# A change to a kernel

A Trainium2 kernel in raw Bass. Each change is traced through the code before it is run; then its result is given, and at the end why.

## The inputs

The reference program's inputs, by name, type and shape:

~~~text
x: float32 [12500, 64]
src: int32 [212500]
dst: int32 [212500]
edge_attr_32: float32 [212500, 32]
edge_type_200: int32 [212500]
L0_gnn_r: float32 [200, 64]
L0_gnn_W: float32 [64, 64]
L1_gnn_W1: float32 [64, 160]
L1_gnn_b1: float32 [64]
L1_gnn_W2: float32 [64, 64]
L1_gnn_b2: float32 [64]
L1_gnn_w_ih: float32 [192, 64]
L1_gnn_w_hh: float32 [192, 64]
L1_gnn_b_ih: float32 [192]
L1_gnn_b_hh: float32 [192]
L2_gnn_W1: float32 [64, 128]
L2_gnn_b1: float32 [128]
L2_gnn_W2: float32 [128, 64]
L2_gnn_b2: float32 [64]
L2_gnn_eps: float32 [1]
L3_gnn_W_l: float32 [64, 64]
L3_gnn_b_l: float32 [64]
L3_gnn_W_r: float32 [64, 64]
~~~

## The kernel

This version passes the check below. Parts that the changes do not touch are left out, as marked.

~~~python
from contextlib import ExitStack
import concourse.bass as bass
from concourse import mybir
ALU = mybir.AluOpType
ACT = mybir.ActivationFunctionType
AX_X = mybir.AxisListType.X
F32 = mybir.dt.float32
BF16 = mybir.dt.bfloat16
I32 = mybir.dt.int32
P = 128
N_NODES = 12500
N_EDGES = 212500
F = 64
# ... lines 14 to 16 left out
NP = J * P
# ... lines 18 to 22 left out
K = 8
ST = K * P
SUPERS = -(-N_EDGES // ST)
# ... lines 26 to 31 left out
ROW = F + 1
SHARE = 4
SHARE_LOG = 2
GT = 4
SPAN_GROUPS = GT * P
SPAN_ROWS = SHARE * SPAN_GROUPS
SPANS = -(-(-(-(EP + (SHARE - 1) * JU * P) // SPAN_ROWS)) // 4) * 4
# ... lines 39 to 42 left out
PACK = 2 * P
W = 80
# ... lines 45 to 47 left out
RING = 4
TURNS = SUPERS // RING
# ... lines 50 to 56 left out
def need(eng, sem, value):
    if not (isinstance(value, int) and value <= 0):
        eng.wait_ge(sem, value)
def first_then_loop(eng, n):
    yield 0
    with eng.Fori(1, n) as i:
        yield i
def first_loop_last(eng, n):
    yield 0
    with eng.Fori(1, n - 1) as i:
        yield i
    yield n - 1
def tiles_of(s):
    return LAST_TILES if isinstance(s, int) and s == SUPERS - 1 else K
def gnn_kernel(nc, x_in, src_steps, src_rows, src_cols, dst_cols, edge_t, w0bd, w1ab, w1c, w2x, wihx, whx,
               w21, b21, w22, b22, eps_in, wl3, wr3b, out):
    with ExitStack() as ctx:
        def sb(c, name, shape, dt=F32):
            return c.enter_context(nc.sbuf_tensor(name, shape, dt))
        def psum(c, name, shape, dt=F32):
            return c.enter_context(nc.psum_tensor(name, shape, dt))
        def lasting_sem(name):
            return ctx.enter_context(nc.semaphore(name))
        stage_sems = []
        def sem(name):
            stage_sems.append(nc.alloc_semaphore(name=name))
            return stage_sems[-1]
# ... lines 84 to 87 left out
        u_tab = nc.dram_tensor("u_tab", [NP, F], F32).ap()
        dinv_tab = nc.dram_tensor("dinv_tab", [J, P], F32).ap()
# ... lines 90 to 111 left out
        iotab = sb(ctx, "iotab", [P, P], BF16)
        pidx = sb(ctx, "pidx", [P, 1])
        at_row = sb(ctx, "at_row", [P, 2])
        minus_pidx = sb(ctx, "minus_pidx", [P, 1])
        zero_t = sb(ctx, "zero_t", [P, P])
# ... lines 117 to 128 left out
        def hold(eng, semaphore, value):
            if not (isinstance(value, int) and value <= 0):
                eng.wait_ge(semaphore, value)
                eng.sem_inc(passed, 1)
# ... lines 133 to 190 left out
        with ExitStack() as ph:
# ... lines 192 to 251 left out
            with nc.Block() as block:
# ... lines 253 to 298 left out
                def _(act):
# ... lines 300 to 307 left out
                    nc.scalar.activation(w2x_sb[0:F, F + 1:F + 2], w2x_sb[0:F, F:F + 1], ACT.Copy,
                                         scale=-1.0).then_inc(b2_negated, 1)
# ... lines 310 to 316 left out
                    for j in range(J):
                        nc.scalar.activation(h_nm[:, j, :], x_nm[:, j, :], ACT.Identity,
                                             bias=stat[:, 1, j:j + 1]).then_inc(x_centered, 1)
# ... lines 320 to 327 left out
                    nc.scalar.activation(stat[:, 3, :], stat[:, 2, :], ACT.Sqrt, scale=1.0 / F,
                                         bias=eps_c[:, 0:1]).then_inc(x_rooted, 1)
                    act.wait_ge(rstd_ready, 1)
                    for j in range(J):
                        nc.scalar.activation(h_nm[:, j, :], h_nm[:, j, :], ACT.Relu,
                                             scale=stat[:, 4, j:j + 1]).then_inc(x_scaled, 1)
# ... lines 334 to 338 left out
                def _(dve):
# ... lines 340 to 346 left out
                    def codes(tiles):
                        step(dve.tensor_scalar(code_i[:, 0, tiles], cols_i[:, 0, tiles], P - 1, None, ALU.bitwise_and))
                        step(dve.tensor_scalar(code_i[:, 1, tiles], cols_i[:, 0, tiles], 7, None, ALU.arith_shift_right))
                        settled()
                        dve.tensor_copy(src_lo[:, tiles], code_i[:, 0, tiles]).then_inc(his_coded, 1)
                        dve.tensor_copy(hi_b[:, tiles], code_i[:, 1, tiles]).then_inc(his_coded, 1)
                        settled()
                    def one_hots(low, high):
# ... lines 355 to 465 left out
                def _(pe):
                    def count(low, high):
# ... lines 468 to 479 left out
                    pe.matmul(ps_deg[:, 0:J], identb[:, :], zero_b[:, 0:J], start=True, stop=False,
                              skip_group_check=True)
# ... lines 482 to 506 left out
        def window_parts_of(s, eng, table=meta):
            word = eng.value_load(table[0:1, bass.ds(s, 1)], min_val=0, max_val=BASE_MAX * PACK + PACK - 1)
            return word // PACK, word % PACK
        def window_parts(i, b, eng, table=meta):
            return window_parts_of(2 * i + b, eng, table)
        def before(eng, s):
            return eng.value_load(cumx[0:1, bass.ds(s, 1)], min_val=0, max_val=SUPERS * PACK)
        def further(eng, base, w):
            return nc.s_assert_within(base + (w + 1) * W, 0, BASE_MAX, skip_runtime_bounds_check_because=
                                      "windows end with the one that holds the greatest destination")
        end_stage()
        with ExitStack() as ph:
            rel = sb(ph, "rel", [P, 2, K])
            relb = sb(ph, "relb", [P, 2, K], BF16)
# ... lines 521 to 528 stand in the diff
            one_lo = sb(ph, "one_lo0", [P, 2, K, P], BF16)
            one_hi = sb(ph, "one_hi0", [P, 2, K, JU], BF16)
            dup = sb(ph, "dup", [P, 2, K, P], BF16)
            next_at = sb(ph, "next_at", [P, 2, JU])
            picked = sb(ph, "picked", [P, 2, K // 2, JU])
            at_f = sb(ph, "at_f", [P, 2, K // 2])
            row_at = sb(ph, "row_at", [P, RING, K], I32)
            msg = sb(ph, "msg", [P, RING, K, ROW])
            ps_dst = psum(ph, "ps_dst", [P, K, P])
            ps_msg = psum(ph, "ps_msg", [P, 2, K, F])
# ... lines 539 to 550 stand in the diff
                                         "at_summed", "at_ready", "cleared"))
            CODED = K + 2
            with nc.Block() as block:
                @block.sync
                def _(sp):
                    dinv_of = dinv_tab.rearrange("j (p a) -> (j p) a", a=1)
                    sp.dma_start(lo_row[:, 0, :], lo_tab[0:1, :].to_broadcast([P, ST])).then_inc(lo_in[0], 16)
                    sp.wait_ge(table_stored, 16 * CHUNKS)
                    sp.wait_ge(dinv_stored, 16)
                    for i in first_then_loop(sp, TURNS):
                        for r in range(RING):
# ... lines 562 to 570 stand in the diff
                                         ).then_inc(lo_in[1 - b], 16)
                            with sp.If(more > 0):
                                seen = before(sp, s)
# ... lines 574 to 582 stand in the diff
                        sp.wait_ge(lo_in[b], 16 * (SUPERS // 2 + (b == 0)))
                @block.vector
                def _(dve):
                    def relate(b, s):
                        need(dve, dst_spread, s - 1)
                        dve.tensor_scalar(rel[:, b, :], dstf[:, bass.ds(s * K, K)], base_all[:, bass.ds(s, 1)], -1.0,
                                          ALU.subtract, ALU.max).then_inc(rel_f, 1)
                        dve.wait_ge(rel_f, s + 1)
                        dve.tensor_scalar(relb[:, b, :], rel[:, b, :], float(P), None, ALU.min).then_inc(rel_ready, 1)
                    def codes(b, s, loaded):
                        tiles = bass.ds(s * K, K)
                        need(dve, at_done, K * (s - 1))
                        need(dve, at_read, 2 * (s - 1))
                        dve.tensor_tensor(one_lo[:, b, :, :], ps_const[:, 1:2, :].to_broadcast([P, K, P]),
                                          lo_f[:, tiles, None].to_broadcast([P, K, P]), ALU.is_equal).then_inc(coded, 1)
                        dve.tensor_tensor(one_hi[:, b, :, :], ps_const[:, 1:2, 0:JU].to_broadcast([P, K, JU]),
                                          hi_f[:, tiles, None].to_broadcast([P, K, JU]), ALU.is_equal).then_inc(coded, 1)
                        hold(dve, lo_in[b], loaded)
                        for k in range(K):
                            dve.scalar_tensor_tensor(out=dup[:, b, k, :], in0=lo_row[:, b, k * P:(k + 1) * P],
                                                     scalar=lo_f[:, bass.ds(s * K + k, 1)], in1=ps_const[:, 0, :],
                                                     op0=ALU.is_equal, op1=ALU.mult).then_inc(coded, 1)
                    def places(i, r, h):
# ... lines 606 to 608 left out
                        dve.tensor_tensor(picked[:, h, :, :], ps_at[:, h, :, 0:JU],
                                          one_hi[:, r % 2, K // 2 * h:K // 2 * (h + 1), :], ALU.mult).then_inc(at_read, 1)
# ... lines 611 to 613 left out
                        hold(dve, sent[r], LANDED * i)
                        hold(dve, at_summed, 2 * s + h + 1)
                        dve.tensor_copy(row_at[:, r, K // 2 * h:K // 2 * (h + 1)], at_f[:, h, :]).then_inc(at_ready, 1)
# ... lines 617 to 639 stand in the diff
                                dve.drain()
                                with dve.Fori(0, more) as w:
                                    hold(dve, dstx_spread, seen + w + 1)
                                    dve.tensor_scalar(relx[:, :], relx[:, :], -float(W), None, ALU.add)
                                    dve.drain()
                                    dve.tensor_scalar(relxb[:, :], relx[:, :], -1.0, float(P), ALU.max,
                                                      ALU.min).then_inc(relx_ready, 1)
                                    hold(dve, msg_main, s + 1)
# ... lines 648 to 654 stand in the diff
                def _(pe):
                    def spread(b, s):
                        need(pe, hot_ready, s)
                        pe.wait_ge(rel_ready, s + 1)
                        for k in range(K):
# ... lines 660 to 677 stand in the diff
                    pe.sem_inc(msgx_done, 1)
# ... lines 679 to 701 stand in the diff
                                        last = pe.matmul(ps_dst[:, k, :], relxb[:, k:k + 1].to_broadcast([P, P]),
                                                         identb[:, :], start=True, stop=True)
                                    last.then_inc(dstx_spread, 1)
# ... lines 705 to 716 stand in the diff
                        hold(act, next_added, t + 1)
                        hold(act, at_done, t - 1)
                        nc.scalar.activation(next_at[:, k % 2, :], ps_next[:, 0:JU], ACT.Copy).then_inc(next_kept, 1)
                    def square_lo(b, s, h, loaded):
                        hold(act, lo_in[b], loaded)
                        hold(act, lo_turned, 2 * s + h - 1)
                        nc.scalar.activation(lo_sq[:, h, :], lo_row[:, b, h * (ST // 2):(h + 1) * (ST // 2)], ACT.Square,
                                             bias=minus_pidx[:, 0:1]).then_inc(lo_squared, 1)
                    def turn_lo(b, s, h):
                        hold(act, lo_squared, 2 * s + h + 1)
                        hold(act, at_done, K * (s - 1))
                        nc.scalar.activation(lo_t[:, b, h * (K // 2):(h + 1) * (K // 2), :].rearrange("p k e -> p (k e)"),
                                             lo_sq[:, h, :], ACT.Relu, bias=1.0, scale=-1.0).then_inc(lo_turned, 1)
# ... lines 730 to 733 left out
                    for i in first_then_loop(act, TURNS):
                        for r in range(RING):
# ... lines 736 to 740 left out
                                    square_lo(1 - b, s + 1, k // 2, 32 * i + 16 * ((r + 1) // 2 + 1))
                                if k in (1, 3):
                                    turn_lo(1 - b, s + 1, k // 2)
# ... lines 744 to 750 stand in the diff
                    for i in first_loop_last(pool, TURNS):
                        for r in range(RING):
                            s = RING * i + r
                            hold(pool, msg_copied, 2 * s + 2)
# ... lines 755 to 760 left out
                    for r in range(RING):
                        pool.wait_ge(sent[r], LANDED * TURNS - 16 * (K - LAST_TILES) * (r == RING - 1))
        end_stage()
        early.close()
        with ExitStack() as ph:
            SPAN_TURNS = SPANS // RING
            landed_rows = sb(ph, "landed_rows", [P, RING, GT, SHARE, ROW])
            pairs = sb(ph, "pairs", [P, 2, GT, 2, F])
            shares_of = sb(ph, "shares_of", [P, 2, GT, F])
            hot = sb(ph, "hot0", [P, 2, GT, P])
            heads = sb(ph, "heads", [1, SPANS + 1])
            head_rows = sb(ph, "head_rows", [1, 2, SPANS])
# ... lines 773 to 788 stand in the diff
                return word // PACK2, word % PACK2
            with nc.Block() as block:
                @block.sync
                def _(sp):
                    first_rows = sorted_tab.rearrange("(a s r) f -> a s (r f)", a=1, r=SPAN_ROWS)
                    sp.dma_start(heads[:, 0:SPANS, None], first_rows[:, :, F:ROW], allow_slow_non_contiguous=True).then_inc(heads_in, 16)
                    for i in first_then_loop(sp, SPAN_TURNS):
# ... lines 796 to 802 stand in the diff
                                         .rearrange("(p n) f -> p (n f)", p=P)).then_inc(landed[r], 16)
                @block.gpsimd
                def _(pool):
                    for i in first_then_loop(pool, SPAN_TURNS):
                        for r in range(RING):
                            s = RING * i + r
                            b = r % 2
                            hold(pool, seg_main, s - 1)
                            hold(pool, seg_past, s - 1)
                            hold(pool, paired, s + 1)
                            pool.tensor_tensor(shares_of[:, b, :, :], pairs[:, b, :, 0, :], pairs[:, b, :, 1, :],
                                               ALU.add).then_inc(grouped, 1)
                @block.vector
                def _(dve):
                    def one_hots(r, base):
                        return dve.scalar_tensor_tensor(
                            out=hot[:, r % 2, :, :], in0=ps_iota[:, 0:1, :].to_broadcast([P, GT, P]), scalar=base,
                            in1=landed_rows[:, r, :, 0, F:ROW].to_broadcast([P, GT, P]), op0=ALU.add, op1=ALU.is_equal)
                    def accumulate(r, s):
                        b = r % 2
                        base, more = span_parts(s, dve)
# ... lines 824 to 826 left out
                        dve.tensor_tensor(cols, cols, ps_seg[0:F, b, 0, :], ALU.add).then_inc(acc_done, 1)
                        with dve.If(more > 0):
                            hold(dve, acc_done, s + 1)
                            dve.tensor_copy(base_x[:, :], span_base[:, bass.ds(s, 1)])
                            dve.drain()
                            with dve.Fori(0, more) as w:
                                dve.tensor_scalar(base_x[:, :], base_x[:, :], float(P), None, ALU.add)
                                dve.drain()
                                one_hots(r, base_x[:, 0:1]).then_inc(segx_hot, 1)
                                dve.drain()
                                seen = dve.value_load(more_r[0:1, 0, bass.ds(s, 1)], min_val=0, max_val=SPANS * PACK2)
                                hold(dve, segx_done, seen + w + 1)
                                far = acc_t[0:F, bass.ds(nc.s_assert_within(
                                    base + (w + 1) * P, 0, BASE_MAX, skip_runtime_bounds_check_because=
                                    "spans end with the window that holds the greatest source"), P)]
                                dve.tensor_tensor(far, far, ps_seg[0:F, b, 0, :], ALU.add)
                                dve.drain()
                        dve.sem_inc(sums_past, 1)
                    dve.tensor_copy(ps_iota[:, 0, :], iotab[:, :]).then_inc(iota_set, 1)
                    dve.memset(one_row[:, :], 1.0).then_inc(one_set, 1)
                    dve.memset(heads[:, SPANS:SPANS + 1], float(PAD_NODE)).then_inc(tail_set, 1)
                    dve.wait_ge(iota_set, 1)
                    dve.wait_ge(tail_set, 1)
                    dve.wait_ge(heads_in, 16)
                    dve.tensor_tensor(more_r[:, 0, :], heads[:, 1:SPANS + 1], heads[:, 0:SPANS],
                                      ALU.subtract).then_inc(meta_step, 1)
                    dve.wait_ge(meta_step, 1)
                    dve.tensor_scalar(more_r[:, 1, :], more_r[:, 0, :], 7, None, ALU.arith_shift_right).then_inc(meta_step, 1)
                    dve.wait_ge(meta_step, 2)
                    dve.tensor_copy(head_rows[:, 0, :], more_r[:, 1, :]).then_inc(meta_step, 1)
                    dve.wait_ge(meta_step, 3)
                    dve.scalar_tensor_tensor(out=span_meta[:, :], in0=heads[:, 0:SPANS], scalar=float(PACK2),
                                             in1=head_rows[:, 0, :], op0=ALU.mult, op1=ALU.add).then_inc(meta_step, 1)
                    dve.tensor_tensor_scan(head_rows[:, 1, :], head_rows[:, 0, :], head_rows[:, 0, :], 0.0, ALU.add,
                                           ALU.bypass).then_inc(meta_step, 1)
                    dve.wait_ge(meta_step, 5)
                    dve.tensor_tensor(more_r[:, 0, :], head_rows[:, 1, :], head_rows[:, 0, :],
                                      ALU.subtract).then_inc(meta_step, 1)
                    dve.wait_ge(base_spread, 1)
                    dve.tensor_copy(span_base[:, :], ps_base[:, 0:SPANS + 1]).then_inc(base_kept, 1)
                    dve.wait_ge(base_kept, 1)
                    dve.wait_ge(meta_step, 6)
                    for i in first_then_loop(dve, SPAN_TURNS):
                        for r in range(RING):
                            s = RING * i + r
                            hold(dve, grouped, s - 1)
# ... lines 873 to 883 stand in the diff
                        for k in range(GT):
                            last = pe.matmul(ps_seg[0:F, b, 0, :], shares_of[:, b, k, :], hot[:, b, k, :], start=(k == 0),
                                             stop=(k == GT - 1))
                        return last
                    def further_products(b, s):
                        base, more = span_parts(s, pe)
                        with pe.If(more > 0):
                            seen = pe.value_load(more_r[0:1, 0, bass.ds(s, 1)], min_val=0, max_val=SPANS * PACK2)
                            with pe.Fori(0, more) as w:
                                hold(pe, segx_hot, seen + w + 1)
                                products(b).then_inc(segx_done, 1)
                            pe.drain()
                        pe.sem_inc(seg_past, 1)
                    pe.wait_ge(one_set, 1)
                    pe.wait_ge(tail_set, 1)
                    pe.wait_ge(heads_in, 16)
                    pe.matmul(ps_base[:, 0:SPANS + 1], one_row[:, :], heads[:, :], start=True,
                              stop=True).then_inc(base_spread, 1)
                    pe.wait_ge(meta_step, 6)
# ... lines 903 to 915 stand in the diff
            AB = 2
            LAG = 13
            ends = (7, 14, 20, GROUPS)
# ... lines 919 to 925 left out
            out_ready, upd_ready, x_updated = (sem(f"n0_{n}") for n in ("out_ready", "upd_ready", "x_updated"))
            turned, turned_copied, ab_done, ab_copied = (
                sem(f"n0_{n}") for n in ("turned", "turned_copied", "ab_done", "ab_copied"))
            ab_out = [sem(f"n0_ab_out{b}") for b in range(3)]
            def chunk_of(g):
                return sum(g >= e for e in ends)
            with nc.Block() as block:
                @block.sync
                def _(sp):
                    for g in range(GROUPS):
                        sp.wait_ge(ab_copied, g + 1)
                        for end, tab in enumerate((a_tab, b_tab)):
                            rows_of = tab[g * GN:(g + 1) * GN, :].rearrange("(j p) f -> p j f", p=P)
                            sp.dma_start(rows_of, ab[:, g % 3, end, :, :]).then_inc(ab_out[g % 3], 16)
                    for b in range(3):
                        sp.wait_ge(ab_out[b], 32 * len(range(b, GROUPS, 3)))
                @block.gpsimd
                def _(pool):
                    for g in range(GROUPS):
                        cols = slice(g * JG, (g + 1) * JG)
                        pool.wait_ge(upd_ready, g + 1)
                        pool.tensor_tensor(x_nm[:, cols, :], x_nm[:, cols, :], upd[:, g % 3, :, :],
                                           ALU.add).then_inc(x_updated, 1)
                @block.vector
                def _(dve):
                    for g in range(GROUPS):
# ... lines 952 to 954 left out
                        dve.tensor_tensor(upd[:, g % 3, :, :], ps_out[:, g % AB, 0:JG, :],
                                          dinv[:, g * JG:(g + 1) * JG, None].to_broadcast([P, JG, F]),
                                          ALU.mult).then_inc(upd_ready, 1)
# ... lines 958 to 1050 left out
        with ExitStack() as ph:
# ... lines 1052 to 1060 left out
            hot = sb(ph, "hot1", [P, 2, K, W])
            act_rows = sb(ph, "act_rows", [P, 2, K, F + 1])
            ps_dst = psum(ph, "ps_dst1", [P, K, P])
            ps_pre = psum(ph, "ps_pre", [P, 2, K, F])
            ps_seg = psum(ph, "ps_seg1", [P, 2, 4, P])
            ps_iota = psum(ph, "ps_iota1", [P, 4, P])
            idx_in, win_in, edge_in, landed = ([sem(f"l1_{n}{r}") for r in range(RING)]
                                               for n in ("idx_in", "win_in", "edge_in", "landed"))
            edge_w_in = sem("l1_edge_w_in")
            iota_set, cleared, ones_ready, win_x, rel_f, rel_ready, dst_spread, hot_t_ready, hot_ready = (
                sem(f"l1_{n}") for n in ("iota_set", "cleared", "ones_ready", "win_x", "rel_f", "rel_ready", "dst_spread",
                                         "hot_t_ready", "hot_ready"))
            relx_ready, dstx_spread, hotx_ready, prex_done, segx_hot, segx_done = (
                sem(f"l1_{n}") for n in ("relx_ready", "dstx_spread", "hotx_ready", "prex_done", "segx_hot", "segx_done"))
            pre_main, pre_done, pre_added, act_ready, seg_main, acc_done = (
                sem(f"l1_{n}") for n in ("pre_main", "pre_done", "pre_added", "act_ready", "seg_main", "acc_done"))
            with nc.Block() as block:
                @block.sync
                def _(sp):
                    for i in first_then_loop(sp, TURNS):
                        for r in range(RING):
                            s = RING * i + r
                            base, more = window_parts_of(s, sp)
# ... lines 1084 to 1098 left out
                def _(pool):
                    gather_rows(pool, idx, idx_in, a_tab, a_rows, landed, pre_added)
                @block.vector
                def _(dve):
                    def one_hots(b, offsets):
                        return dve.tensor_tensor(hot[:, b, :, :], ps_iota[:, 0:1, 0:W].to_broadcast([P, K, W]),
                                                 offsets[:, :, None].to_broadcast([P, K, W]), ALU.is_equal)
# ... lines 1106 to 1111 left out
                    def relate(b, s):
                        need(dve, dst_spread, s - 1)
                        need(dve, hot_ready, s - 1)
                        dve.tensor_scalar(rel[:, b, :], dstf[:, bass.ds(s * K, K)], base_all[:, bass.ds(s, 1)], -1.0,
                                          ALU.subtract, ALU.max).then_inc(rel_f, 1)
                        dve.wait_ge(rel_f, s + 1)
                        dve.tensor_scalar(relb[:, b, :], rel[:, b, :], float(P), None, ALU.min).then_inc(rel_ready, 1)
# ... lines 1119 to 1123 left out
                    def further_sums(b, s):
                        base, more = window_parts_of(s, dve)
# ... lines 1126 to 1140 left out
                    for i in first_loop_last(dve, TURNS):
                        for r in range(RING):
                            s = RING * i + r
                            b = r % 2
                            last_base, more = window_parts_of(s, dve, meta_lag)
# ... lines 1146 to 1182 left out
                    base, more = window_parts_of(SUPERS - 1, dve)
# ... lines 1184 to 1186 left out
                def _(pe):
                    def spread(b, s):
                        need(pe, hot_t_ready, s)
                        pe.wait_ge(rel_ready, s + 1)
                        for k in range(K):
                            last = pe.matmul(ps_dst[:, k, :], relb[:, b, k:k + 1].to_broadcast([P, P]), identb[:, :],
                                             start=True, stop=True)
                        last.then_inc(dst_spread, 1)
# ... lines 1195 to 1202 left out
                    def further_sums(b, s):
                        base, more = window_parts_of(s, pe)
# ... lines 1205 to 1216 left out
                    for i in first_then_loop(pe, TURNS):
                        for r in range(RING):
                            s = RING * i + r
                            b = r % 2
                            last_base, more = window_parts_of(s, pe, meta_lag)
# ... lines 1222 to 1251 left out
                            pe.matmul(ps_pre[:, b, K - 1, :], zero_t[0:ENDS, :], ends_w[:, r, :], start=False, stop=True,
                                      skip_group_check=True).then_inc(pre_done, 1)
# ... lines 1254 to 1257 left out
                def _(act):
                    for r in range(RING):
                        act.dma_start(ends_w[W:ENDS, r, :], w1c).then_inc(edge_w_in, 16)
                    act.wait_ge(ones_ready, 1)
                    for i in first_then_loop(act, TURNS):
                        for r in range(RING):
                            s = RING * i + r
                            b = r % 2
                            hold(act, pre_added, s + 1)
                            nc.scalar.activation(act_rows[:, b, :, 0:F], pre[:, b, :, :], ACT.Relu).then_inc(act_ready, 1)
# ... lines 1268 to 1289 left out
                def _(sp):
                    sp.dma_start(cnt_tab.rearrange("(a j) p -> a (j p)", a=1), acc_t[F:F + 1, :]).then_inc(cnt_out, 16)
                    sp.wait_ge(cnt_out, 16)
                    sp.dma_start(cnt_j[:, :], cnt_tab).then_inc(cnt_back, 16)
                    sp.wait_ge(cnt_back, 16)
                    norm.store(sp, h2_tab, 1)
# ... lines 1296 to 1407 left out
        def edge_sums(layer, table):
            with ExitStack() as ph:
# ... lines 1410 to 1412 left out
                hot = sb(ph, f"hot{layer}", [P, 2, K, W])
                ps_seg = psum(ph, f"ps_seg{layer}", [P, 2, 4, P])
                ps_iota = psum(ph, f"ps_iota{layer}", [P, 4, P])
# ... lines 1416 to 1428 left out
                landed = [sem(f"l{layer}_landed{r}") for r in range(RING)]
                cleared, iota_set, rel_ready, hot_ready, seg_main, seg_done, acc_done, segx_hot, segx_done = (
# ... lines 1431 to 1434 left out
                    def _(sp):
                        load_indices(sp, idx, idx_in, landed)
                    @block.gpsimd
                    def _(pool):
                        gather_rows(pool, idx, idx_in, table, rows_of, landed, seg_done)
                    @block.vector
                    def _(dve):
                        def one_hots(b, offsets):
                            return dve.tensor_tensor(hot[:, b, :, :], ps_iota[:, 0:1, 0:W].to_broadcast([P, K, W]),
                                                     offsets[:, :, None].to_broadcast([P, K, W]), ALU.is_equal)
# ... lines 1445 to 1496 left out
                        def _(act):
                            for i in first_then_loop(act, TURNS):
                                hold(act, pair_turned, i)
                                nc.scalar.activation(h_pair[:, :, :], h_nm[:, bass.ds(2 * i, 2), :],
                                                     ACT.Copy).then_inc(pair_staged, 1)
# ... lines 1502 to 1624 left out
                def _(sp):
                    norm.store(sp, h3_tab, 2)
# ... lines 1627 to 1640 left out
                def _(pe):
                    for g in range(NG):
                        if g >= 4:
                            pe.wait_ge(meaned, g - 3)
                        for q in range(GB):
                            j = g * GB + q
                            last = pe.matmul(ps_l[:, g % 4, q, :], acc_t[:, j * P:(j + 1) * P], wl3_sb[:, :],
                                             start=True, stop=True)
                        last.then_inc(l_done, 1)
# ... lines 1650 to 1667 left out
                def _(pool):
                    for g in range(NG):
                        cols = slice(g * GB, (g + 1) * GB)
                        pool.wait_ge(meaned, g + 1)
                        pool.tensor_tensor(lin[:, g % LIN, :, :], lin[:, g % LIN, :, :], h_nm[:, cols, :],
                                           ALU.add).then_inc(summed, 1)
                @block.sync
                def _(sp):
                    first = 0
                    for end in ends:
                        cc = slice(first * GB, end * GB)
                        sp.wait_ge(x_done, end)
                        sp.dma_start(by_node(out)[:, cc, :], x_nm[:, cc, :]).then_inc(stored, 16)
                        first = end
                    sp.wait_ge(stored, 16 * len(ends))
# ... lines 1683 to 1748 left out
~~~

## The check

Each version is built for the chip and then run in the instruction-level simulator with its race detector on. The run must end, and the outputs must be finite and agree with the reference within bounds. A version can fail by a data race, a semaphore race, a deadlock, NaN or inf, wrong values, a read of memory that it has not written, or a refusal by the build. The simulator fills memory that was never written with NaN and refuses most reads of bytes that still belong to an earlier tile.

## Change 1, to the kernel above

~~~diff
--- before.py
+++ after.py
@@ -521,8 +521,8 @@
             relx = sb(ph, "relx", [P, K])
             relxb = sb(ph, "relxb", [P, K], BF16)
             hot_t = sb(ph, "hot_t", [P, 2, K, P])
-            u_win = sb(ph, "u_win", [P, 2, F])
-            d_win = sb(ph, "d_win", [P, 2, 1])
+            u_win = sb(ph, "u_win", [P, RING, F])
+            d_win = sb(ph, "d_win", [P, RING, 1])
             lo_row = sb(ph, "lo_row", [P, 2, ST], BF16)
             lo_sq = sb(ph, "lo_sq", [P, 2, ST // 2], BF16)
             lo_t = sb(ph, "lo_t", [P, 2, K, P])
@@ -539,12 +539,12 @@
             ps_at = psum(ph, "ps_at0", [P, 2, K // 2, P])
             ps_next = psum(ph, "ps_next", [P, 4 * P])
             ps_const = psum(ph, "ps_const", [P, 4, P])
-            win_in = [sem(f"l0_win_in{b}") for b in range(2)]
+            win_in = [sem(f"l0_win_in{r}") for r in range(RING)]
             lo_in = [sem(f"l0_lo_in{b}") for b in range(2)]
             win_x, rel_f, rel_ready, dst_spread, hot_ready, consts_set = (
                 sem(f"l0_{n}") for n in ("win_x", "rel_f", "rel_ready", "dst_spread", "hot_ready", "consts_set"))
-            relx_ready, dstx_spread, hotx_ready, msgx_done, msg_main, msg_done, msg_copied = (
-                sem(f"l0_{n}") for n in ("relx_ready", "dstx_spread", "hotx_ready", "msgx_done", "msg_main", "msg_done",
+            relx_ready, dstx_spread, hotx_ready, msgx_done, msg_main, msg_past, msg_copied = (
+                sem(f"l0_{n}") for n in ("relx_ready", "dstx_spread", "hotx_ready", "msgx_done", "msg_main", "msg_past",
                                          "msg_copied"))
             coded, lo_squared, lo_turned, next_added, next_kept, at_done, at_read, at_summed, at_ready, cleared = (
                 sem(f"l0_{n}") for n in ("coded", "lo_squared", "lo_turned", "next_added", "next_kept", "at_done", "at_read",
@@ -562,9 +562,10 @@
                             s = RING * i + r
                             b = r % 2
                             base, more = window_parts_of(s, sp)
-                            hold(sp, msg_done, s - 1)
-                            sp.dma_start(d_win[:, b, :], dinv_of[bass.ds(base, P), :]).then_inc(win_in[b], 16)
-                            sp.dma_start(u_win[:, b, :], u_tab[bass.ds(base, P), :]).then_inc(win_in[b], 16)
+                            hold(sp, msg_main, s - RING + 1)
+                            hold(sp, msg_past, s - RING + 1)
+                            sp.dma_start(d_win[:, r, :], dinv_of[bass.ds(base, P), :]).then_inc(win_in[r], 16)
+                            sp.dma_start(u_win[:, r, :], u_tab[bass.ds(base, P), :]).then_inc(win_in[r], 16)
                             hold(sp, lo_squared, 2 * s)
                             hold(sp, coded, CODED * s)
                             sp.dma_start(lo_row[:, 1 - b, :], lo_tab[bass.ds(s + 1, 1), :].to_broadcast([P, ST])
@@ -574,9 +575,9 @@
                                 with sp.Fori(0, more) as w:
                                     hold(sp, msg_main, s + 1)
                                     hold(sp, msgx_done, seen + w + 1)
-                                    sp.dma_start(d_win[:, b, :],
+                                    sp.dma_start(d_win[:, r, :],
                                                  dinv_of[bass.ds(further(sp, base, w), P), :]).then_inc(win_x, 16)
-                                    sp.dma_start(u_win[:, b, :],
+                                    sp.dma_start(u_win[:, r, :],
                                                  u_tab[bass.ds(further(sp, base, w), P), :]).then_inc(win_x, 16)
                                     hold(sp, win_x, (seen + w + 1) * 32)
                     for b in range(2):
@@ -617,23 +618,30 @@
                     dve.tensor_copy(ps_const[:, 0, :], later[:, :]).then_inc(consts_set, 1)
                     dve.tensor_copy(ps_const[:, 1, :], iotab[:, :]).then_inc(consts_set, 1)
                     dve.wait_ge(consts_set, 2)
+                    def hot_rows(i, r, s):
+                        need(dve, msg_main, s - 1)
+                        need(dve, msg_past, s - 1)
+                        dve.wait_ge(dst_spread, s + 1)
+                        hold(dve, win_in[r], 32 * i + 32)
+                        dve.tensor_scalar(hot_t[:, r % 2, :, :], ps_dst[:, :, :], at_row[:, 0:1], d_win[:, r, 0:1],
+                                          ALU.is_equal, ALU.mult).then_inc(hot_ready, 1)
                     relate(0, 0)
                     codes(0, 0, 16)
-                    for i in first_then_loop(dve, TURNS):
+                    hot_rows(0, 0, 0)
+                    for i in first_loop_last(dve, TURNS):
                         for r in range(RING):
                             s = RING * i + r
                             b = r % 2
+                            is_last = isinstance(s, int) and s == SUPERS - 1
                             word = dve.value_load(meta[0:1, bass.ds(s, 1)], min_val=0, max_val=BASE_MAX * PACK + PACK - 1)
                             more = word % PACK
-                            need(dve, msg_done, s - 1)
-                            dve.wait_ge(dst_spread, s + 1)
-                            hold(dve, win_in[b], 64 * i + 32 * (r // 2 + 1))
-                            dve.tensor_scalar(hot_t[:, b, :, :], ps_dst[:, :, :], at_row[:, 0:1], d_win[:, b, 0:1],
-                                              ALU.is_equal, ALU.mult).then_inc(hot_ready, 1)
-                            relate(1 - b, s + 1)
-                            codes(1 - b, s + 1, 32 * i + 16 * ((r + 1) // 2 + 1))
-                            for h in range(2):
-                                places(i, r, h)
+                            if not is_last:
+                                relate(1 - b, s + 1)
+                                codes(1 - b, s + 1, 32 * i + 16 * ((r + 1) // 2 + 1))
+                            places(i, r, 0)
+                            if not is_last:
+                                hot_rows(i + (r + 1) // RING, (r + 1) % RING, s + 1)
+                            places(i, r, 1)
                             with dve.If(more > 0):
                                 seen = before(dve, s)
                                 dve.tensor_copy(relx[:, :], rel[:, b, :])
@@ -648,7 +656,7 @@
                                     hold(dve, msgx_done, seen + w + 1)
                                     hold(dve, dstx_spread, seen + w + 2)
                                     hold(dve, win_x, (seen + w + 1) * 32)
-                                    dve.tensor_scalar(hot_t[:, b, :, :], ps_dst[:, :, :], at_row[:, 0:1], d_win[:, b, 0:1],
+                                    dve.tensor_scalar(hot_t[:, b, :, :], ps_dst[:, :, :], at_row[:, 0:1], d_win[:, r, 0:1],
                                                       ALU.is_equal, ALU.mult).then_inc(hotx_ready, 1)
                                     dve.drain()
                 @block.tensor
@@ -660,18 +668,24 @@
                             last = pe.matmul(ps_dst[:, k, :], relb[:, b, k:k + 1].to_broadcast([P, P]), identb[:, :],
                                              start=True, stop=True)
                         last.then_inc(dst_spread, 1)
-                    def place(b, s, k):
-                        h, q = divmod(k, K // 2)
+                    def count(b, s, k):
                         if k == 0:
                             pe.wait_ge(coded, CODED * (s + 1))
                         hold(pe, next_kept, K * s + k + 1)
                         pe.matmul(ps_next[:, 0:JU], one_lo[:, b, k, :], one_hi[:, b, k, :], start=False, stop=False,
                                   skip_group_check=True).then_inc(next_added, 1)
+                    def look_up(b, s, k):
+                        h, q = divmod(k, K // 2)
+                        if k == 0:
+                            pe.wait_ge(coded, CODED * (s + 1))
+                        hold(pe, next_kept, K * s + k + 1)
                         if q == 0:
                             pe.wait_ge(lo_turned, 2 * s + h + 1)
                             need(pe, at_read, 2 * s + h - 1)
                         pe.matmul(ps_at[:, h, q, 0:JU], lo_t[:, b, k, :], next_at[:, k % 2, :], start=True, stop=False,
                                   skip_group_check=True)
+                    def add_earlier(b, k):
+                        h, q = divmod(k, K // 2)
                         pe.matmul(ps_at[:, h, q, 0:JU], dup[:, b, k, :], one_hi[:, b, k, :], start=False, stop=True,
                                   skip_group_check=True).then_inc(at_done, 1)
                     pe.sem_inc(dstx_spread, 1)
@@ -679,23 +693,34 @@
                     pe.matmul(ps_next[:, 0:JU], ident[:, :], first_at[:, :], start=True, stop=False,
                               skip_group_check=True).then_inc(next_added, 1)
                     spread(0, 0)
-                    for i in first_then_loop(pe, TURNS):
+                    count(0, 0, 0)
+                    for i in first_loop_last(pe, TURNS):
                         for r in range(RING):
                             s = RING * i + r
                             b = r % 2
+                            is_last = isinstance(s, int) and s == SUPERS - 1
                             word = pe.value_load(meta[0:1, bass.ds(s, 1)], min_val=0, max_val=BASE_MAX * PACK + PACK - 1)
                             more = word % PACK
                             for k in range(K):
-                                place(b, s, k)
+                                look_up(b, s, k)
                                 if k == 0:
                                     need(pe, msg_copied, 2 * (s - 1))
-                                    hold(pe, win_in[b], 64 * i + 32 * (r // 2 + 1))
+                                    hold(pe, win_in[r], 32 * i + 32)
                                     pe.wait_ge(hot_ready, s + 1)
-                                last = pe.matmul(ps_msg[:, b, k, :], hot_t[:, b, k, :], u_win[:, b, :], start=(k == 0),
-                                                 stop=False, skip_group_check=True)
+                                last = pe.matmul(ps_msg[:, b, k, :], hot_t[:, b, k, :], u_win[:, r, :], start=(k == 0),
+                                                 stop=(k == K - 1), skip_group_check=True)
+                                add_earlier(b, k)
+                                if k < K - 1:
+                                    count(b, s, k + 1)
+                                elif not is_last:
+                                    count(1 - b, s + 1, 0)
+                                if k == K // 2 - 1 and not is_last:
+                                    spread(1 - b, s + 1)
                             last.then_inc(msg_main, 1)
                             with pe.If(more > 0):
                                 seen = before(pe, s)
+                                if not is_last:
+                                    hold(pe, hot_ready, s + 2)
                                 with pe.Fori(0, more) as w:
                                     hold(pe, relx_ready, seen + w + 1)
                                     for k in range(K):
@@ -705,12 +730,11 @@
                                     hold(pe, hotx_ready, seen + w + 1)
                                     hold(pe, win_x, (seen + w + 1) * 32)
                                     for k in range(K):
-                                        last = pe.matmul(ps_msg[:, b, k, :], hot_t[:, b, k, :], u_win[:, b, :],
-                                                         start=False, stop=False, skip_group_check=True)
+                                        last = pe.matmul(ps_msg[:, b, k, :], hot_t[:, b, k, :], u_win[:, r, :],
+                                                         start=False, stop=(k == K - 1), skip_group_check=True)
                                     last.then_inc(msgx_done, 1)
-                            pe.matmul(ps_msg[:, b, K - 1, :], zero_t[:, :], u_win[:, b, :], start=False, stop=True,
-                                      skip_group_check=True).then_inc(msg_done, 1)
-                            spread(1 - b, s + 1)
+                                pe.drain()
+                            pe.sem_inc(msg_past, 1)
                 @block.scalar
                 def _(act):
                     def keep_next(t, k):
@@ -744,7 +768,8 @@
                             nc.scalar.activation(acc_t[0:F, bass.ds(s * F, F)], zero_t[0:F, 0:F], ACT.Copy).then_inc(cleared, 1)
                             hold(act, sent[r], LANDED * i)
                             nc.scalar.activation(msg[:, r, :, F], srcf[:, bass.ds(s * K, K)], ACT.Copy).then_inc(msg_copied, 1)
-                            hold(act, msg_done, s + 1)
+                            hold(act, msg_main, s + 1)
+                            hold(act, msg_past, s + 1)
                             nc.scalar.activation(msg[:, r, :, 0:F], ps_msg[:, b, :, :], ACT.Copy).then_inc(msg_copied, 1)
                 @block.gpsimd
                 def _(pool):
@@ -773,16 +798,20 @@
             more_r = sb(ph, "more_r", [1, 2, SPANS], I32)
             span_meta = sb(ph, "span_meta", [1, SPANS], I32)
             span_base = sb(ph, "span_base", [P, SPANS + 1])
+            offsets_a = sb(ph, "offsets_a", [P, GT])
+            off_sq = sb(ph, "off_sq", [P, GT, P], BF16)
             base_x = sb(ph, "base_x", [P, 1])
             one_row = sb(ph, "one_row", [1, P])
             ps_seg = psum(ph, "ps_seg0", [P, 2, 4, P])
             ps_iota = psum(ph, "ps_iota0", [P, 4, P])
             ps_base = psum(ph, "ps_base0", [P, 4 * P])
             landed = [sem(f"s0_landed{r}") for r in range(RING)]
-            (heads_in, tail_set, one_set, iota_set, meta_step, base_spread, base_kept, paired, hot_ready, grouped, seg_main,
+            hot_ready = [sem(f"s0_hot_ready{b}") for b in range(2)]
+            off_ready, off_squared = sem("s0_off_ready"), sem("s0_off_squared")
+            (heads_in, tail_set, one_set, iota_set, meta_step, base_spread, base_kept, paired, grouped, seg_main,
              seg_past, acc_done, sums_past, segx_hot, segx_done) = (
                 sem(f"s0_{n}") for n in ("heads_in", "tail_set", "one_set", "iota_set", "meta_step", "base_spread",
-                                         "base_kept", "paired", "hot_ready", "grouped", "seg_main", "seg_past", "acc_done",
+                                         "base_kept", "paired", "grouped", "seg_main", "seg_past", "acc_done",
                                          "sums_past", "segx_hot", "segx_done"))
             def span_parts(s, eng):
                 word = eng.value_load(span_meta[0:1, bass.ds(s, 1)], min_val=0, max_val=BASE_MAX * PACK2 + PACK2 - 1)
@@ -796,7 +825,7 @@
                         for r in range(RING):
                             s = RING * i + r
                             hold(sp, paired, s - RING + 1)
-                            hold(sp, hot_ready, s - RING + 1)
+                            hold(sp, hot_ready[r % 2], 2 * i + r // 2 - 1)
                             hold(sp, sums_past, s - RING + 1)
                             sp.dma_start(landed_rows[:, r, :, :, :].rearrange("p g n f -> p (g n f)"),
                                          sorted_tab[bass.ds(s * SPAN_ROWS, SPAN_ROWS), :]
@@ -873,11 +902,35 @@
                             hold(dve, landed[r], 16 * i + 16)
                             dve.tensor_tensor(pairs[:, r % 2, :, :, :], landed_rows[:, r, :, 0:2, 0:F],
                                               landed_rows[:, r, :, 2:4, 0:F], ALU.add).then_inc(paired, 1)
-                            hold(dve, seg_main, s - 1)
-                            one_hots(r, span_base[:, bass.ds(s, 1)]).then_inc(hot_ready, 1)
+                            if r % 2 == 0:
+                                hold(dve, seg_main, s - 1)
+                                one_hots(r, span_base[:, bass.ds(s, 1)]).then_inc(hot_ready[0], 1)
                             if not (isinstance(s, int) and s == 0):
                                 accumulate((r - 1) % RING, s - 1)
                     accumulate(RING - 1, SPANS - 1)
+                @block.scalar
+                def _(act):
+                    act.wait_ge(iota_set, 1)
+                    act.wait_ge(base_kept, 1)
+                    for i in first_then_loop(act, SPAN_TURNS):
+                        for r in (1, 3):
+                            s = RING * i + r
+                            odd = 2 * i + r // 2
+                            hold(act, off_squared, GT * odd)
+                            hold(act, landed[r], 16 * i + 16)
+                            nc.scalar.activation(offsets_a[:, :], landed_rows[:, r, :, 0, F], ACT.Identity,
+                                                 bias=span_base[:, bass.ds(s, 1)], scale=-1.0).then_inc(off_ready, 1)
+                            hold(act, off_ready, odd + 1)
+                            hold(act, hot_ready[1], odd)
+                            for k in range(GT):
+                                nc.scalar.activation(off_sq[:, k, :], ps_iota[:, 0, :], ACT.Square,
+                                                     bias=offsets_a[:, k:k + 1]).then_inc(off_squared, 1)
+                            hold(act, off_squared, GT * odd + GT)
+                            hold(act, seg_main, s - 1)
+                            hold(act, seg_past, s - 1)
+                            hold(act, sums_past, s - 1)
+                            nc.scalar.activation(hot[:, 1, :, :], off_sq[:, :, :], ACT.Relu, bias=1.0,
+                                                 scale=-1.0).then_inc(hot_ready[1], 1)
                 @block.tensor
                 def _(pe):
                     def products(b):
@@ -903,13 +956,13 @@
                     for i in first_then_loop(pe, SPAN_TURNS):
                         for r in range(RING):
                             s = RING * i + r
+                            if not (isinstance(s, int) and s == 0):
+                                further_products((r - 1) % 2, s - 1)
                             hold(pe, acc_done, s - 1)
                             hold(pe, sums_past, s - 1)
                             hold(pe, grouped, s + 1)
-                            hold(pe, hot_ready, s + 1)
+                            hold(pe, hot_ready[r % 2], 2 * i + r // 2 + 1)
                             products(r % 2).then_inc(seg_main, 1)
-                            if not (isinstance(s, int) and s == 0):
-                                further_products((r - 1) % 2, s - 1)
                     further_products(1, SPANS - 1)
         end_stage()
         with ExitStack() as ph:
~~~

### Trace

1. The hunks, in order.
- `u_win`, `d_win`, `win_in`: 2 slots become RING = 4; `msg_done` becomes `msg_past`.
- SP: window loads go to slot `r`, after `msg_main` and `msg_past` reach `s - 3`.
- DVE: `hot_rows` runs one super ahead, between `places(i, r, 0)` and `places(i, r, 1)`.
- PE: `place` splits into `count`, `look_up`, `add_earlier`; `spread` moves to k = 3; the zero matmul goes; `pe.drain()` and `sem_inc(msg_past)` come in.
- ACT: waits on `msg_main` and `msg_past`.
- Span stage: `offsets_a`, `off_sq`, `hot_ready[0..1]`, `off_ready`, `off_squared`; a new ACT block writes `hot[:, 1]` and reads `ps_iota`; PE runs `further_products` first.

2. Counts. SUPERS = ceil(212500/1024) = 208, TURNS = 52. Slot r gets two DMAs a turn, so `32 * i + 32` is full landing. `hot_rows(i + (r + 1) // RING, (r + 1) % RING, s + 1)` at s = 3 names turn 1, slot 0, value 64. SP issues super 4 after `msg_main >= 1`, and `hot_rows(0)` has already consumed 32, since PE needed `hot_ready >= 1`. `msg_past >= s - 3` covers the further-window readers of the slot. The last super skips `relate`, `codes`, `spread`, `hot_rows`; `hot_ready` ends at 208, which is what PE waits for at s = 207.

3. Does the new order cycle? PE: `spread(0)`, `count(0,0,0)` needs `coded >= 10` from `codes(0,0,16)` and `next_kept >= 1`. At k = 3 `spread(1)` needs `hot_ready >= 1` and `rel_ready >= 2`; `relate(1)` is DVE's first act in s = 0. `codes(1)` needs `lo_in[1]`, and SP issues that after `coded >= 0`. `places(0,0,0)` presumably waits on `at_done` (those lines are left out); `add_earlier(0..3)` precede `spread`. `hot_rows(1)` needs `dst_spread >= 2`, given at k = 3. At k = 4 `look_up` needs `at_read >= 2s`, old. At k = 7 `count(1-b, s+1, 0)` needs `coded >= 10(s+2)`, issued early in DVE's super s. `next_kept >= t+1` needs `next_added >= t+1` (count t-1, issued) and `at_done >= t-1` (`add_earlier(t-2)`, issued). No cycle in the printed lines.

4. `ps_next` and `next_at`. `count(t)` waits `next_kept >= t+1`, so ACT's read of `ps_next` is finished. `keep_next(t)` overwrites `next_at[:, k % 2]`, read by `look_up(t-2)`; `at_done >= t-1` comes from `add_earlier(t-2)`, issued after it. The Trainium skill, "TensorE: Matmul & The Clock Gate", states that matmuls start and finish in program order, so that increment covers the earlier read.

5. `one_lo` reuse. `codes(s)` waits `at_done >= K(s-1)`, the last `add_earlier` of super s-2. All counts of s-2 were issued before it (`count(b, s, 7)` at k = 6), so the rewrite is ordered.

6. `ps_dst` with further windows. PE's If waits `hot_ready >= s + 2`, so `hot_rows(s+1)` has read `ps_dst` before the relx spread overwrites it. `spread(s+2)` follows the If, whose matmuls waited on `hotx_ready`. DVE issues `hot_rows(s+1)` before its own If, and it needs only `msg_main >= s`, `msg_past >= s`, and `win_in` for s+1. SP issues window s+1 after its own If of super s.

7. That last dependency needs following. With `more > 0` at super s, SP's loop holds `msg_main >= s+1`, `msgx_done >= seen+w+1`, loads, and holds `win_x`. For w = 0, `msgx_done` is met by the initial `sem_inc(msgx_done, 1)` plus earlier windows. With `more = 1`, SP leaves the If, then loads window s+1, whose holds `msg_past >= s-2` are met; `hot_rows(s+1)` proceeds, PE proceeds. With `more >= 2`, SP at w = 1 waits `msgx_done >= seen+2`, which PE gives only after `hot_ready >= s+2`, which needs `win_in` of s+1, which SP issues after the loop: a cycle. A super holds 1024 of 212500 edges over 12500 nodes, about 60 destinations if sorted; two further windows need a span beyond 160. The data is not printed; with even degrees `more >= 2` is unlikely. Possible, not certain.

8. `msg_past` is a sequencer increment with no drain when `more == 0`; every waiter pairs it with `msg_main` at the same value, which carries completion. ACT's read of `ps_msg[:, b]` (8·64·4 = 2048 bytes, one bank each) is guarded against PE by `msg_copied >= 2(s-1)`. The further matmuls add after `stop=True` with `start=False`; the Trainium skill, "PSUM — Partial Sum Buffer", says the last flag has no effect on the bits, and `skip_group_check=True` is set.

9. Span stage, ACT's SBUF traffic. `offsets_a` rewrite waits `off_squared >= 4·odd`; `off_sq` rewrite waits `hot_ready[1] >= odd`; `hot[:, 1]` write waits `seg_main`, `seg_past`, `sums_past >= s-1`. `seg_past` reaches s-1 after `further_products(s-2)`, at the head of PE's trip s-1. `sums_past >= s-1` comes from `accumulate(s-2)` in DVE's trip s-1. Neither needs ACT's super s. SP's `2i + r//2 - 1` at s = 5 is 1: ACT's Relu of s = 1, which follows its read of `landed_rows[:, 1]`. Values: `offsets_a = span_base - key`, square of `iota + offsets_a`, `Relu(1 - sq)` gives 1 only at equality; bf16 rounding keeps nonzero squares at 1 or above.

10. `ps_iota`: [P, 4, P] fp32 is 2048 bytes, one bank. Before the change only DVE read it. Now ACT reads `ps_iota[:, 0, :]` in four Square activations for odd s, while DVE reads `ps_iota[:, 0:1, :]` in `one_hots` for even s, all 128 partitions. Is anything between them? ACT's squares for s = 1 wait on `iota_set`, `base_kept`, `landed[1] >= 16`, `off_ready >= 1`; the holds at 0 vanish. DVE's `one_hots(0)` waits on `base_kept`, `meta_step >= 6`, `landed[0] >= 16`. ACT never waits on `hot_ready[0]`; DVE never waits on `off_squared` or `hot_ready[1]` there. `landed[1]` is issued by SP with holds at negative values, so it carries no DVE progress. Both reads are free after `base_kept`. In the middle, squares for s = 5 and `one_hots(4)` are likewise unordered: `landed[1] >= 32` implies `paired >= 2`, `hot_ready[1] >= 1`, `sums_past >= 2`, none of which covers `one_hots(4)`. The PSUM page of the Trainium skill states that ScalarE and VectorE reads of one bank and quadrant at once collide, read against read included, raising an error and returning wrong data. This is an unordered two-engine access to one bank from the first trip, independent of data.

11. Ranking. The cycle of step 7 lies in the earlier stage but needs `more >= 2`, which the sizes make unlikely. The bank conflict of step 10 is present on every schedule as a missing order. The version should fail there, on `ps_iota`, provided the detector counts reads against reads in a bank.

Verdict before the run: it fails with a data race (chance of passing: 33 in 100).

### Result

The version failed with a data race.

~~~text
PsumBankConflict: PSUM bank conflict (core 0): Activation READ(ps_iota0) and the earlier DVE READ(ps_iota0) both use PSUM bank 2, partitions 0-31, and nothing orders them: the earlier instruction is DVE instruction #4232 and engine Activation is only synchronized with DVE instructions through #4230.
Prior Instruction I-6703 : DVE TensorScalarPtr out=[dt.float32@hot0_set:[[1024, 128], [1, 512]]] in=[dt.float32@ps_iota0_set:[[512, 128], [0, 4], [1, 128]], dt.float32@span_base_set:[[125, 128], [1, 1]], dt.float32@landed_rows_set+64:[[4160, 128], [260, 4], [0, 128]]] op0=AluOpType.add reverse0=False op1=AluOpType.is_equal reverse1=False apply_transpose=False is_tensor_scalar_addr=False is_scalar_tensor_tensor=True is_tensor_tensor_scan=False negate_second_output=False  update:S[s0_hot_ready0]++1
Current Instruction I-7358 : ACT Activation out=[dt.bfloat16@off_sq_set:[[512, 128], [1, 128]]] in=[dt.float32@ps_iota0_set:[[512, 128], [1, 128]], dt.float32@offsets_a_set:[[4, 128], [1, 1]], 1, 0] func=ActivationFunctionType.Square  update:S[s0_off_squared]++1
~~~

## Trying a fix

Step 10 found it: the Activation READ is the `ACT.Square` into `off_sq`; DVE #4232 is `one_hots` updating `s0_hot_ready0`, beyond the synchronized #4230. Both read `ps_iota0`, bank 2. ACT needs another source; SBUF `iotab` holds the values copied there, so no cross-engine wait is needed.

~~~diff
--- before.py
+++ after.py
@@ -924,5 +924,5 @@
                             hold(act, hot_ready[1], odd)
                             for k in range(GT):
-                                nc.scalar.activation(off_sq[:, k, :], ps_iota[:, 0, :], ACT.Square,
+                                nc.scalar.activation(off_sq[:, k, :], iotab[:, :], ACT.Square,
                                                      bias=offsets_a[:, k:k + 1]).then_inc(off_squared, 1)
                             hold(act, off_squared, GT * odd + GT)
~~~

ACT then reads no PSUM in the span stage, which leaves the DVE as the only reader of `ps_iota`. `iotab` outlives the stages, and its bf16 integers 0 to 127 are exact, so the one-hots keep their values. No allocation or semaphore count changes. The remaining risk is a second fault behind the first, in the reordered span products or a left-out line; the printed waits for `hot`, `off_sq` and `ps_seg` appear complete. Chance of passing: 88 in 100.

The patched version passed the check.

The run confirms that reading `iotab` removes the bank conflict and that no further fault shows on this input; the patched version was not run on a chip. It cures the fault without a new wait or a lost overlap, and ACT still builds the odd one-hots. ACT's `iota_set` wait no longer serves its reads. The cycle of step 7, for `more >= 2`, is untouched in the earlier stage.

## Why change 1 failed

The rule comes from the Trainium skill, "PSUM — Partial Sum Buffer": two engines on one bank and quadrant collide, read against read included. Before the change only DVE used the bank in the printed lines of the span stage, so no two engines met on it there. A chip would be harmed whenever the reads overlap: that page reports a collision error and wrong read data (not run on a chip here).

The trace in hindsight. Step 10 decided it. Two sentences are too broad, though neither bears on the fault: step 3's "No cycle in the printed lines" does not hold for the case of `more >= 2` that step 7 finds, and step 6's "needs only" leaves out the wait of `hot_rows` on `dst_spread >= s + 2`. The result settles step 11's doubt: the detector counts read against read in a bank. Step 3 rested on left-out lines of `places`; step 7 guessed that `more >= 2` is rare. The patched version keeps those lines and passes, so that cycle did not arise on this input; the runs do not show that it cannot on another.

To carry over. When work moves to another engine and two engines then use one PSUM bank in the same 32-partition quadrant, check that something orders their accesses, even where both only read; otherwise, for a constant, one reader can take a copy in SBUF or in another bank.
